# A change to a kernel

A Trainium2 kernel in raw Bass. Each change is traced through the code before it is run; then its result is given, and at the end why.

## The inputs

From the reference program:

~~~python
kernel_name = 'mk_adj_resnorm_d1_adj_r2_649efa'
_drawn_inputs = setup_inputs
def setup_inputs(seed: int=0):
    np.random.seed(seed)
    _w = jnp.asarray
    def _rec_inputs():
        import jax
        import jax.numpy as jnp
        _gk = jax.random.key(seed)
        x = -0.000929 + 1 * jax.random.normal(jax.random.fold_in(_gk, 1), (8192, 128), jnp.float32)
        _w = (1.0 + jnp.arange(8192, dtype=jnp.float32)) ** (-0.5)
        _w = _w / _w.mean()
        _pij = jnp.clip(0.00195312 * _w[:, None] * _w[None, :], 0.0, 1.0)
        _a = jax.random.uniform(jax.random.fold_in(_gk, 2), (8192, 8192)) < _pij
        _af = _a.astype(jnp.float32)
        adj = _af
        return (x, adj)
    x, adj = _rec_inputs()
    def _L0_gnn_setup():
        import jax, jax.numpy as jnp
        import numpy as np
        N, IN_DIM, OUT_DIM, HEADS = (2048, 128, 128, 4)
        D_K = OUT_DIM // HEADS
        NEG_SLOPE = 0.2
        key = jax.random.key(seed)
        k1, k2, k3, k4, k5 = jax.random.split(key, 5)
        H = jax.random.normal(k1, (N, IN_DIM), dtype=jnp.float32)
        A = jax.random.randint(k2, (N, N), 0, 2).astype(jnp.float32)
        W = jax.random.normal(k3, (OUT_DIM, IN_DIM), dtype=jnp.float32) * (1.0 / np.sqrt(IN_DIM))
        a_l = jax.random.normal(k4, (HEADS, D_K), dtype=jnp.float32) * 0.1
        a_r = jax.random.normal(k5, (HEADS, D_K), dtype=jnp.float32) * 0.1
        return {'H': H, 'A': A, 'W': W, 'a_l': a_l, 'a_r': a_r}
    _L0_gnn_all = _L0_gnn_setup()
    _L0_gnn_in = {k: v for k, v in _L0_gnn_all.items() if k in ('W', 'a_l', 'a_r')}
    del _L0_gnn_all
    return {'x': x, 'adj': adj, 'L0_gnn_W': _L0_gnn_in['W'], 'L0_gnn_a_l': _L0_gnn_in['a_l'], 'L0_gnn_a_r': _L0_gnn_in['a_r']}
def setup_inputs(seed=0):
    import zlib
    import numpy as np
    out = dict(_drawn_inputs(seed))
    spreads = {}
    factors = {}
    for name, (base, spread) in spreads.items():
        noise = np.random.default_rng([zlib.crc32(name.encode()), seed]).standard_normal(out[name].shape)
        drawn = base * np.exp(spread * noise) if base else spread * noise
        out[name] = jnp.asarray(drawn.astype(out[name].dtype))
    for name, factor in factors.items():
        out[name] = (out[name] * factor).astype(out[name].dtype)
    return out
~~~

## The kernel

This version passes the check below. Parts that the changes do not touch are left out, as marked.

~~~python
import numpy as np
import concourse.bass as bass
from concourse import mybir
from contextlib import ExitStack
def gat_kernel(nc, x, adj, W, a_l, a_r, out):
    fp32, bf16, fp8, i16, i32 = mybir.dt.float32, mybir.dt.bfloat16, mybir.dt.float8e4, mybir.dt.int16, mybir.dt.int32
    ALU, ACT, AX = mybir.AluOpType, mybir.ActivationFunctionType, mybir.AxisListType
    P = 128
    N, D = x.shape
    H, DK = a_l.shape
    SLOPE, EPS = 0.2, 1e-5
    NT = N // P
    SUB = 8
    HALF = SUB * P
    CHUNK = 2 * HALF
    NC = N // CHUNK
    JC = 2 * SUB
    STEPS = NT // 2
    BITS = 4
    QUADS = NT // BITS
    E = DK + 1
    S3 = 3 * E
    VW = 2 * S3
    WH = H * DK + 2 * H
    XG = NT // 4
    G = 8
    NG = NT // G
    EVERY_STEPS = STEPS // NG
    BIG = 2.0 ** 100
    BIT_VALUE = [2.0 ** -6, 2.0 ** -5, 2.0 ** -3, 2.0]
    FACTOR = [0.125 / v for v in BIT_VALUE]
    UNITS = [[(0, half, 2 * pair + u) for u in range(2)] for half in range(2) for pair in range(2)]
    UNITS += [[(c, u, h) for u in range(2)] for c in range(1, NC) for h in range(H)]
    PASSES = len(UNITS)
    JUST_MADE = 2
    Q = PASSES * STEPS
    WHERE = [(w, s) for w in range(PASSES) for s in range(STEPS)]
    def narrow(w):
        return UNITS[w][0][2] != UNITS[w][1][2]
    BLOCKS = [(0, half, m) for half in range(2) for m in range(QUADS)] + [(c, half, m) for c in range(1, NC) for m in range(QUADS) for half in range(2)]
    NB = len(BLOCKS)
# ... lines 42 to 56 stand in the diff
        return [(i, u) for i in range(2) for u in range(2)] if narrow(w) else [(i, None) for i in range(2)]
    def on_vector(q):
        w, s = WHERE[q]
# ... lines 60 to 77 stand in the diff
    IN_BANK = [PB] * (FIRST_BANKS + 1) + [PB - 1] * 3
    BANKS = len(IN_BANK)
    START = [sum(IN_BANK[:b]) for b in range(BANKS)]
    PLACE = [(b, k) for b in range(BANKS) for k in range(IN_BANK[b])]
    assert len(PLACE) == ITEMS
    ctx = ExitStack()
    with ctx:
        def sb(name, shape, dt):
            return ctx.enter_context(nc.sbuf_tensor(name, shape, dt))
        def sem(name):
            return ctx.enter_context(nc.semaphore(name))
# ... lines 89 to 94 left out
        cmask = sb("cmask", [P, CR, 2, 2, HALF], fp8)
        vring = sb("vring", [P, VR, 2, 2 * VW], bf16)
        rtab = sb("rtab", [P, NT, 2 * H], fp32)
        uu = sb("uu", [P, NC, 2, H, JC], fp32)
        identf = sb("identf", [P, P], fp32)
# ... lines 100 to 107 left out
        acc = sb("acc", [P, ITEMS, E], fp32)
# ... lines 109 to 111 left out
        wgt = sb("wgt", [P, ITEMS], fp32)
        st = sb("st", [P, JC, 6], fp32)
        mv = sb("mv", [P, JC, 2], fp32)
        epsc = sb("epsc", [P, 2 * JC], fp32)
        vrs = sb("vrs", [P, JC], fp32)
        nmr = sb("nmr", [P, JC], fp32)
# ... lines 118 to 121 left out
        pm = late[:, 0:ITEMS * DK].rearrange("p (i d) -> p i d", d=DK)
        ov, em = (late[:, (2 + k) * JC * DK:(3 + k) * JC * DK].rearrange("p (i d) -> p i d", d=DK) for k in range(2))
        zz = late[:, 4 * JC * DK:4 * JC * DK + JC * D].rearrange("p (j d) -> p j d", d=D)
# ... lines 125 to 131 left out
        lcols = small[:, 0:NT * H].rearrange("p (c n) -> p c n", c=NC)
        lrw = small[:, NT * H:2 * NT * H].rearrange("p (c h j) -> p c h j", h=H, j=JC)
        tl = small[:, 2 * NT * H:3 * NT * H].rearrange("p (c h j) -> p c h j", h=H, j=JC)
        um = small[:, 3 * NT * H:5 * NT * H].rearrange("p (b c n) -> p b c n", b=2, c=NC)
        dr = small[:, 5 * NT * H:6 * NT * H].rearrange("p (t h) -> p t h", h=H)
# ... lines 137 to 150 stand in the diff
        rmax1_done, rmax_done, rtab_done, dr_done = sem("rmax1_done"), sem("rmax_done"), sem("rtab_done"), sem("dr_done")
        vv_done, tl_done, um_done, uu_done = sem("vv_done"), sem("tl_done"), sem("um_done"), sem("uu_done")
        v_prod, v_hi, v_rest, v_mid, v_lo = (sem(s) for s in ("v_prod", "v_hi", "v_rest", "v_mid", "v_lo"))
        v_out = [sem(f"v_out{k}") for k in range(VS)]
        a_loaded = [sem("a_loaded0"), sem("a_loaded1")]
        tr_done, evac_done, pack_made, diag_done = sem("tr_done"), sem("evac_done"), sem("pack_made"), sem("diag_done")
        v_in = [sem(f"v_in{k}") for k in range(VR)]
        lrow_in, cmp_act, cmp_dve = [sem("lrow_in0"), sem("lrow_in1")], sem("cmp_act"), sem("cmp_dve")
        b_ready, c_ready, half_done, mm_done, bank_free = (sem(s) for s in ("b_ready", "c_ready", "half_done", "mm_done", "bank_free"))
# ... lines 160 to 165 stand in the diff
                eng.wait_ge(s, value)
        def rows_of(c, half):
            return slice(c * CHUNK + half * HALF, c * CHUNK + (half + 1) * HALF)
# ... lines 169 to 176 stand in the diff
                for part in parts:
                    rows = adj[rows_of(c, half), m * BITS * P:(m + 1) * BITS * P][part * HALF // 2:(part + 1) * HALF // 2]
                    sp.dma_start(abuf[:, n % 2, part * SUB // 2:(part + 1) * SUB // 2],
                                 rows.rearrange("(j p) m -> p j m", p=P)).then_inc(a_loaded[n % 2], 16)
            def store_l(c):
                sp.wait_ge(l_copied, c + 1)
                sp.dma_start(l_dram[c].rearrange("h j p -> (h j) p"), l_t[0:H * JC, c]).then_inc(l_stored, 16)
            def load_lrow(w):
                if w >= 2:
                    sp.wait_ge(cmp_act, (w - 1) * STEPS)
                    sp.wait_ge(cmp_dve, ON_VECTOR[(w - 1) * STEPS])
                c, half, h = UNITS[w][0]
                if narrow(w):
                    src = l_dram[c:c + 1, h:h + 2, half * SUB:(half + 1) * SUB].rearrange("o u j n -> o u (j n)").to_broadcast([P, 2, HALF])
                    sp.dma_start(lrow[:, w % 2], src).then_inc(lrow_in[w % 2], 16)
                else:
                    src = l_dram[c:c + 1, h].rearrange("o j n -> o (j n)").to_broadcast([P, CHUNK])
                    sp.dma_start(lrow[:, w % 2].rearrange("p u n -> p (u n)"), src).then_inc(lrow_in[w % 2], 16)
# ... lines 195 to 206 left out
            def store_v(n):
                h, g = 2 * (n // NG), n % NG
                sp.wait_ge(v_lo, n + 1)
                sp.dma_start(v_dram[h:h + 2, :, G * g:G * g + G].rearrange("u q t w -> q u (t w)"),
                             vt[:, n % VS].rearrange("q u t b e -> q u (t b e)")).then_inc(v_out[n % VS], 16)
            def as_bytes(rows, c, half, s):
                return rows[rows_of(c, half), :].rearrange("(j s w) d -> s w j d", s=2, w=P // 2)[s]
            def load_xr(c, half):
                for s in range(2):
                    sp.dma_start(zz[s::2, half * SUB:(half + 1) * SUB], as_bytes(x, c, half, s)).then_inc(xr_in, 16)
            def store_y(c, half, rows_done):
                sp.wait_ge(y_ready, rows_done)
                for s in range(2):
                    sp.dma_start(as_bytes(out, c, half, s), zz[s::2, half * SUB:(half + 1) * SUB]).then_inc(y_stored, 16)
            sp.dma_start(w_nat[:, :], W[:, :]).then_inc(w_in, 16)
            sp.dma_start(acol[:, 0:1], a_l.rearrange("h (k o) -> (h k) o", o=1)).then_inc(a_in, 16)
# ... lines 223 to 233 stand in the diff
            loaded, turned = 2, AHEAD
            for q in range(Q):
                w, s = WHERE[q]
                while loaded < NB and loaded - 1 <= turned:
                    load_block(loaded)
# ... lines 239 to 253 left out
                if w % 4 == 0 and w > 0:
                    c = w // 4
                    if s == 24:
                        for half in range(2):
                            if (c - 1, half) != (0, 0):
                                store_y(c - 1, half, ROWS_DONE[c + 1])
                    if s == 28:
                        sp.wait_ge(y_stored, 32 * 2 * c)
# ... lines 262 to 269 stand in the diff
            pe.wait_ge(consts, 1)
            pe.wait_ge(w_in, 16)
            nc.tensor.transpose(psum[:, BANKS - 1, 0:P], w_nat[:, :], identf[:, :]).then_inc(w_tr, 1)
            pe.wait_ge(ablk_done, 1)
# ... lines 274 to 283 stand in the diff
                wait(pe, wh_copied, 2 * (g - 1))
                wait(pe, lc_done, g - 1)
                for j in range(4):
                    last = nc.tensor.matmul(psum[:, 2 + 2 * (g % 2) + j // 2, (j % 2) * WH:(j % 2 + 1) * WH], x_t[:, g % 2, j], w_t[:, :],
                                            start=(j % 2 == 0), stop=True, skip_group_check=True)
# ... lines 289 to 298 stand in the diff
                pe.wait_ge(a_loaded[n % 2], 32 * (n // 2 + 1))
                wait(pe, evac_done, n)
                for k in range(BITS):
                    for j in range(SUB):
                        block_hi = abuf[:, n % 2, j, k * P:(k + 1) * P].bitcast(bf16)[:, 1::2]
                        last = nc.tensor.matmul(trp[:, j * P // 2:(j + 1) * P // 2], block_hi, pack[:, k], start=(k == 0 and j == 0), stop=True,
                                                skip_group_check=True)
                last.then_inc(tr_done, 1)
            for g in range(XG + 1):
                if g < XG:
                    turn_x(g)
                if g > 0:
# ... lines 311 to 324 stand in the diff
                def product(mask, u, j, b, values):
                    bank, at = PLACE[(b * 2 + u) * SUB + j]
                    opening = s == 0 and bank not in opened
                    if opening:
                        opened.add(bank)
                        wait(pe, bank_free, BANKS * (w - 1) + bank + 1)
# ... lines 331 to 342 left out
                else:
                    pe.wait_ge(v_in[q % VR], 16 * ((q - JUST_MADE * STEPS) // VR + 1))
                pe.wait_ge(b_ready, q + 1)
                for i, u, j in ORDER:
                    last = product(bmask[:, q % BR, u, i], u, j, 0, values(u, i, 0))
                last.then_inc(half_done, 1)
                for n in TURNED[q]:
                    turn_block(n)
                pe.wait_ge(c_ready, q + 1)
                for i, u, j in ORDER:
                    last = product(cmask[:, q % CR, u, i], u, j, 1, values(u, i, 1))
# ... lines 354 to 360 stand in the diff
        def _(act):
            def copy_wh(g):
                act.wait_ge(lc_done, g + 1)
                if g == 0:
                    act.wait_ge(ones_set, 4)
                for b in range(2):
                    at = G * (g // 2) + g % 2 + 4 * b
# ... lines 368 to 377 stand in the diff
                if c == 0 and half == 1:
                    act.wait_ge(uu_done, 2)
                    act.wait_ge(v_prod, NG + 1)
                if c == 1:
                    act.wait_ge(v_prod, JUST_MADE * NG)
                if c > 1:
                    act.wait_ge(c_ready, last_reader(c - 2, half, m) + 1)
                nc.scalar.copy(acache[:, c % 2, half, m].bitcast(i16), trp[:, :]).then_inc(evac_done, 1)
            def part(n, e, src, done):
                nc.scalar.copy(vt[:, n % VS].rearrange("p u t b e -> p (u t b) e")[:, :, e:e + E], src).then_inc(done, 1)
            def highest(n):
                act.wait_ge(v_prod, n + 1)
                if n >= VS:
                    act.wait_ge(v_out[n % VS], 16 * (n // VS))
                    act.wait_ge(mm_done, EVERY_STEPS * (n - VS + 1))
                part(n, 0, vf, v_hi)
            def middle(n):
                act.wait_ge(v_rest, n + 1)
                part(n, E, vr, v_mid)
            def compare(q):
# ... lines 398 to 405 stand in the diff
                for i, u in todo[:len(todo) - on_vector(q)]:
                    h = UNITS[w][u or 0][2]
                    if narrow(w):
                        to, rows = bmask[:, q % BR, u, i], lrow[:, w % 2, u]
                    else:
                        to, rows = bmask[:, q % BR, :, i], lrow[:, w % 2]
                    last = nc.scalar.activation(to, rows, ACT.Relu, bias=rtab[:, 2 * s + i, H + h:H + h + 1], scale=BIG, saturate=False)
# ... lines 413 to 438 stand in the diff
                w, s = WHERE[q]
                if q + AH < Q:
                    compare(q + AH)
# ... lines 442 to 444 left out
                if q == 2:
                    act.wait_ge(um_done, 1)
                    for b in range(2):
                        nc.scalar.activation(uu[:, :, b].rearrange("p c h j -> p c (h j)"), um[:, b], ACT.Exp).then_inc(uu_done, 1)
                if q % EVERY_STEPS == 1 and q // EVERY_STEPS + 1 < JUST_MADE * NG:
                    middle(q // EVERY_STEPS + 1)
                if q % EVERY_STEPS == 3 and q // EVERY_STEPS + 2 < JUST_MADE * NG:
                    highest(q // EVERY_STEPS + 2)
                if s == 5 and w > 0:
                    elu_exp(w - 1)
                for e, (done, js) in enumerate(FINISHED):
# ... lines 456 to 462 stand in the diff
            dve.wait_ge(a_in, 32)
            for h in range(H):
                last = nc.vector.tensor_copy(ablk[h * DK:(h + 1) * DK, h:h + H + 1:H], acol[h * DK:(h + 1) * DK, :])
            last.then_inc(ablk_done, 1)
            dve.wait_ge(w_tr, 1)
            nc.vector.tensor_copy(w_t[:, 0:H * DK], psum[:, BANKS - 1, 0:P]).then_inc(wt_done, 1)
            dve.wait_ge(wa_done, 1)
            nc.vector.tensor_copy(w_t[:, H * DK:WH], psum[:, BANKS - 2, 0:2 * H]).then_inc(wt_done, 1)
            dve.wait_ge(consts, 1)
            dve.wait_ge(fac_set, 2 * BITS)
            def make_pack(k):
                for s in range(2):
                    rows = slice(64 * s, 64 * s + 64)
                    nc.vector.tensor_scalar(pack[rows, k], identf[rows, rows], float(8 << k << 8 * s), None, ALU.mult)
                    last = nc.vector.tensor_scalar(diag[rows, k], identf[rows, rows], float(8 << k << 8 * s), None, ALU.mult)
                if k == BITS - 1:
                    last.then_inc(pack_made, 1)
            def copy_x(g):
# ... lines 481 to 483 left out
                nc.vector.tensor_tensor(x_t[:, g % 2], psum[:, g % 2, :].rearrange("p (t n) -> p t n", n=P), by_tile, ALU.mult).then_inc(x_copied, 1)
            def copy_scores(g):
# ... lines 486 to 489 left out
                to = sc.rearrange("p (g b t i) w -> p g i b t w", b=2, t=2, i=2)[:, g // 2, g % 2]
                nc.vector.tensor_tensor(to, both[:, :, :, H * DK:WH], by_tile.to_broadcast([P, 2, 2, 2 * H]), ALU.mult).then_inc(sc_done, 1)
                cols = lcols[:, g // 4].rearrange("p (h g b t) -> p g b t h", g=4, b=2, t=2)[:, g % 4]
                nc.vector.tensor_tensor(cols, both[:, :, :, H * DK:H * DK + H], by_tile.to_broadcast([P, 2, 2, H]), ALU.mult).then_inc(lc_done, 1)
            def copy_l(c):
# ... lines 495 to 500 stand in the diff
                if g > 0:
# ... lines 502 to 525 stand in the diff
                v5 = vf.rearrange("p (u t b) e -> p u t b e", u=2, b=2)
                for b in range(2):
                    vb = vv[:, G * g:G * g + G, h:h + 2, b].rearrange("p t (u o) -> p u t o", o=1).to_broadcast([P, 2, G, E])
                    last = nc.vector.tensor_tensor(v5[:, :, :, b], w4, vb, ALU.mult)
                last.then_inc(v_prod, 1)
            def rest(n):
                dst = vt[:, n % VS].rearrange("p u t b e -> p (u t b) e")
                dve.wait_ge(v_hi, n + 1)
                wait(dve, v_mid, n)
                wait(dve, v_lo, n)
                nc.vector.tensor_tensor(vr, vf, dst[:, :, 0:E], ALU.subtract).then_inc(v_rest, 1)
            def lowest(n):
                dst = vt[:, n % VS].rearrange("p u t b e -> p (u t b) e")
# ... lines 539 to 545 stand in the diff
                tl_c = tl.rearrange("p c h j -> p c (h j)")
                nc.vector.tensor_scalar(um[:, 0], tl_c, 1.0 - SLOPE, 0.0, ALU.mult, ALU.min)
                nc.vector.tensor_scalar(um[:, 1], tl_c, SLOPE - 1.0, 0.0, ALU.mult, ALU.min).then_inc(um_done, 1)
            def words(ap):
                return ap.bitcast(i32)
            def adj_words(q):
                w, s = WHERE[q]
                c, half, _ = UNITS[w][0]
# ... lines 554 to 560 left out
            def add_diagonal(c, k):
                half, m = k // 2, 4 * c + k
                dve.wait_ge(evac_done, BLOCK_NO[c, half, m] + 1)
                loops = words(acache[:, c % 2, half, m, k % 2 * 4 * P:(k % 2 + 1) * 4 * P])
                nc.vector.tensor_tensor(loops, loops, words(diag.rearrange("p k w -> p (k w)")), ALU.bitwise_or).then_inc(diag_done, 1)
            def compare(q):
                w, s = WHERE[q]
                if s == 0:
                    dve.wait_ge(lrow_in[w % 2], 16 * (w // 2 + 1))
                n = on_vector(q)
                if n == 0:
                    return
                wait(dve, half_done, q - BR + 1)
                wait(dve, c_ready, q - BR + 1)
                todo = compares(w)
                for i, u in todo[len(todo) - n:]:
                    h = UNITS[w][u or 0][2]
                    if narrow(w):
                        to, rows = bmask[:, q % BR, u, i], lrow[:, w % 2, u]
                    else:
                        to, rows = bmask[:, q % BR, :, i], lrow[:, w % 2]
                    last = nc.vector.tensor_scalar(to, rows, rtab[:, 2 * s + i, h:h + 1], None, ALU.is_ge, saturate=False)
                last.then_inc(cmp_dve, 1)
            def bit_of(q):
# ... lines 585 to 592 stand in the diff
                nc.vector.scalar_tensor_tensor(m, adj_words(q), bit_of(q), m, ALU.bitwise_and, ALU.bitwise_and).then_inc(b_ready, 1)
            def mask_c(q):
                dve.wait_ge(b_ready, q + 1)
                wait(dve, mm_done, q - CR + 1)
                nc.vector.scalar_tensor_tensor(mask_words(cmask[:, q % CR]), adj_words(q), bit_of(q), mask_words(bmask[:, q % BR]),
                                               ALU.bitwise_and, ALU.bitwise_xor).then_inc(c_ready, 1)
# ... lines 599 to 610 left out
            def weights(w, part):
                c, half, h = UNITS[w][0]
# ... lines 613 to 618 left out
                if part == 0:
                    dve.wait_ge(bank_free, BANKS * (w + 1))
                    if w == 0:
                        dve.wait_ge(uu_done, 2)
                    nc.vector.tensor_tensor(by_unit(dn[:, :]), by_unit(acc[:, :, DK]), u_w, ALU.mult).then_inc(dn_step, 1)
                if part == 1:
                    dve.wait_ge(dn_step, 4 * w + 1)
                    nc.vector.tensor_tensor(den[:, :], dn[:, 0:ITEMS // 2], dn[:, ITEMS // 2:ITEMS], ALU.add).then_inc(dn_step, 1)
                if part == 2:
                    dve.wait_ge(dn_step, 4 * w + 2)
                    nc.vector.reciprocal(rden[:, :], den[:, :]).then_inc(dn_step, 1)
                if part == 3:
# ... lines 631 to 667 stand in the diff
                    last.then_inc(st_done, 1)
            def moments(e):
                dve.wait_ge(st_done, e + 1)
                for j in FINISHED[e][1]:
                    last = nc.vector.bn_aggr(mv[:, j], st[:, j])
                last.then_inc(mv_ready, 1)
            def mean_part(e):
                js = FINISHED[e][1]
                dve.wait_ge(vrs_done, e + 1)
# ... lines 677 to 691 stand in the diff
                    weights(w - 1, 2)
                if s == 3 and w > 0:
# ... lines 694 to 702 stand in the diff
                    rest(q // EVERY_STEPS + 1)
                if q % EVERY_STEPS == 2:
                    if q // EVERY_STEPS + 1 < JUST_MADE * NG:
                        lowest(q // EVERY_STEPS + 1)
                    if q // EVERY_STEPS + 2 < JUST_MADE * NG:
# ... lines 708 to 711 left out
                if w == 1 and s in (12, 14):
                    add_diagonal(0, 2 + (s - 12) // 2)
# ... lines 714 to 720 stand in the diff
                if s == 2 and w > 0:
                    weights(w - 1, 3)
                if s == 3 and w > 0:
                    add_halves(w - 1)
# ... lines 725 to 728 left out
                for e, (done, js) in enumerate(FINISHED):
                    if w == done + 1:
# ... lines 731 to 735 left out
                        if s == 12:
                            mean_part(e)
            w = PASSES - 1
            take_first_sums(w)
# ... lines 740 to 754 stand in the diff
            nc.gpsimd.memset(identf[:, :], 0.0).then_inc(consts_zero, 1)
            pool.wait_ge(consts_zero, 2)
            nc.gpsimd.affine_select(out=identf[:, :], in_=identf[:, :], compare_op=ALU.not_equal, fill=1.0, base=0,
# ... lines 758 to 761 left out
            for k in range(BITS):
                for i in range(2):
                    column = wh[:, 2 * k + i::G].rearrange("p g (h e) -> p g h e", e=E)[:, :, :, DK]
                    last = nc.gpsimd.memset(column, FACTOR[k])
                last.then_inc(ones_set, 1)
            pool.wait_ge(rmax1_done, 1)
            nc.gpsimd.partition_all_reduce(rmax[:, :], rmax1[:, :], P, bass.bass_isa.ReduceOp.max).then_inc(rmax_done, 1)
# ... lines 769 to 775 stand in the diff
_INS = ['x', 'adj', 'L0_gnn_W', 'L0_gnn_a_l', 'L0_gnn_a_r']
_OUTS = [((8192, 128), 'float32')]
# ... lines 778 to 795 left out
~~~

## The check

Each version is built for the chip and then run in the instruction-level simulator with its race detector on. The run must end, and the outputs must be finite and agree with the reference within bounds. A version can fail by a data race, a semaphore race, a deadlock, NaN or inf, wrong values, a read of memory that it has not written, or a refusal by the build. The simulator fills memory that was never written with NaN and refuses most reads of bytes that still belong to an earlier tile. The race detector takes semaphore waits and drains, with what follows from them, as order. Queue order serves between TensorE's matmuls and transposes, except in the row-tile case below; on another engine it does not order a compute instruction's write after an earlier compute instruction's read, whatever the distance. It also counts as data races, when nothing orders them, two engines on one PSUM bank and 32-partition quadrant, reads included; two matmuls from different row tiles of one tiling mode into one bank and quadrant; and two Pool instructions in which different Q7 cores both read or both write the same 16 partitions, the cores being counted from each operand's start partition. A wait on an engine's compute instruction covers its earlier compute instructions. Most reads of SBUF or PSUM bytes last written under another tensor's name are refused, padding included.

## Change 1, to the kernel above

~~~diff
--- before.py
+++ after.py
@@ -42,15 +42,14 @@
     BLOCK_NO = {b: n for n, b in enumerate(BLOCKS)}
     AHEAD = 2
     FIRST_TURNS = {0: 2, 1: 3, 2: 4, 4: 5, 6: 6, 7: 7, 9: 8, 11: 9, 13: 10, 15: 11, 17: 12, 19: 13, 21: 14, 23: 15}
+    LATER_TURNS = [STEPS + n * 12 // 5 for n in range(3 * QUADS)] + [148 + n * 41 // 10 for n in range(NB - 4 * QUADS)]
     def turned_at(q):
         if q < STEPS:
             return [FIRST_TURNS[q]] if q in FIRST_TURNS else []
-        if q < 4 * STEPS:
-            return [] if q % 2 else [QUADS + (q - STEPS) // 2]
-        n = 4 * QUADS + (q - 4 * STEPS) // 4
-        return [n] if q % 4 == 1 and n < NB else []
+        return [n for n in range(QUADS, NB) if LATER_TURNS[n - QUADS] == q]
     TURNED = [turned_at(q) for q in range(Q)]
     assert [n for t in TURNED for n in t] == list(range(AHEAD, NB))
+    DIAGONALS = [(c, k // 2, 4 * c + k) for c in range(NC) for k in range(4)]
     def last_reader(c, half, m):
         return max(w * STEPS + 2 * EVERY_STEPS * (m // 2) // 2 + EVERY_STEPS - 1 for w in range(PASSES) if (c, half) in [u[:2] for u in UNITS[w]])
     def compares(w):
@@ -60,18 +59,20 @@
         if s % 4 == 3:
             return 0
         if w == 0:
-            return 2 if s % 2 == 0 else 1
+            return 0 if s < 2 else 2 if s % 2 == 0 and s % 8 != 6 else 1
         if w == 1:
             return 0 if s < 6 else (2 if s % 3 == 0 else 1)
         if narrow(w):
-            return 0 if s < 5 else 2
-        return 0 if s < 6 or s in (13, 22, 30) or (w % 4 == 0 and s in (8, 9, 10)) else 1
+            return 0 if s < 5 else 1 if s % 5 == 0 else 2
+        return 0 if s < 6 or s in (10, 17, 22, 29) or (w % 4 == 0 and s in (8, 9)) else 1
     ON_VECTOR = [0]
     for q in range(Q):
         ON_VECTOR.append(ON_VECTOR[q] + (on_vector(q) > 0))
-    FINISHED = [(1, range(0, SUB)), (3, range(SUB, JC))] + [(4 * c + 3, range(JC)) for c in range(1, NC)]
+    FINISHED = [(1, range(0, SUB)), (3, range(SUB, JC))] + [(4 * c + 3, range(JC)) for c in range(1, NC - 1)]
+    FINISHED += [(PASSES - 1, range(0, SUB)), (PASSES - 1, range(SUB, JC))]
+    HALVES = [slice(0, SUB), slice(SUB, JC)]
     ROWS_DONE = [sum(len(js) for _, js in FINISHED[:e]) for e in range(len(FINISHED) + 1)]
-    BR, CR, VR, VS, AH = 6, 3, 4, 3, 3
+    BR, CR, VR, VS, XS, AH = 6, 3, 4, 3, 6, 3
     ITEMS = 4 * SUB
     PB = 512 // S3
     FIRST_BANKS = ITEMS // 2 // PB
@@ -137,14 +138,14 @@
         sc = small[:, 6 * NT * H:8 * NT * H].rearrange("p (t w) -> p t w", w=2 * H)
         l_t = small[:, 8 * NT * H:10 * NT * H].rearrange("p (c n) -> p c n", n=P)
         assert 10 * NT * H <= WHOLE - NT * H * E - QUADS * HALF // 4
-        xs = cmask.rearrange("p s u i n -> p (s u i n)").bitcast(fp32)[:, 0:4 * 4 * P].rearrange("p (s j d) -> p s j d", s=4, d=P)
+        xs = cmask.rearrange("p s u i n -> p (s u i n)").bitcast(fp32).rearrange("p (s j d) -> p s j d", s=XS, d=P)
         x_t = bmask[:, BR - 1].rearrange("p u i n -> p (u i n)").bitcast(fp32).rearrange("p (s t n) -> p s t n", s=2, n=P)
         psum = ctx.enter_context(nc.psum_tensor("psum", [P, BANKS, 512], fp32))
         trp = ctx.enter_context(nc.psum_tensor("trp", [P, HALF // 2], fp32))
         consts_zero, consts, w_in, a_in = sem("consts_zero"), sem("consts"), sem("w_in"), sem("a_in")
         fac_set, ones_set = sem("fac_set"), sem("ones_set")
         w_tr, ablk_done, wa_done, wt_done = (sem(s) for s in ("w_tr", "ablk_done", "wa_done", "wt_done"))
-        x_in = [sem(f"x_in{s}") for s in range(4)]
+        x_in = [sem(f"x_in{s}") for s in range(XS)]
         x_tr, x_copied, wh_done, wh_copied = sem("x_tr"), sem("x_copied"), sem("wh_done"), sem("wh_copied")
         sc_done, lc_done = sem("sc_done"), sem("lc_done")
         l_tr, l_copied, l_stored, l_back, lrw_done = sem("l_tr"), sem("l_copied"), sem("l_stored"), sem("l_back"), sem("lrw_done")
@@ -160,6 +161,7 @@
         dn_step, pm_done, ov_done, mn_done, em_done = (sem(s) for s in ("dn_step", "pm_done", "ov_done", "mn_done", "em_done"))
         xr_in, z_done, o_done, st_done, mv_ready = (sem(s) for s in ("xr_in", "z_done", "o_done", "st_done", "mv_ready"))
         var_done, vrs_done, nmr_done, y_ready, y_stored = (sem(s) for s in ("var_done", "vrs_done", "nmr_done", "y_ready", "y_stored"))
+        last_rows = sem("last_rows")
         block = ctx.enter_context(nc.Block())
         def wait(eng, s, value):
             if not (isinstance(value, int) and value <= 0):
@@ -169,8 +171,8 @@
         @block.sync
         def _(sp):
             def load_x(g):
-                wait(sp, x_tr, g - 3)
-                sp.dma_start(xs[:, g % 4], x[g * 4 * P:(g + 1) * 4 * P, :].rearrange("(j p) d -> p j d", p=P)).then_inc(x_in[g % 4], 16)
+                wait(sp, x_tr, g - XS + 1)
+                sp.dma_start(xs[:, g % XS], x[g * 4 * P:(g + 1) * 4 * P, :].rearrange("(j p) d -> p j d", p=P)).then_inc(x_in[g % XS], 16)
             def load_block(n, parts=range(2)):
                 c, half, m = BLOCKS[n]
                 wait(sp, tr_done, n - 1)
@@ -223,11 +225,14 @@
             sp.dma_start(acol[:, 1:2], a_r.rearrange("h (k o) -> (h k) o", o=1)).then_inc(a_in, 16)
             for g in range(XG):
                 load_x(g)
-                if g in (5, 8, 11, 14):
-                    load_block((g - 5) // 6, [(g - 5) // 3 % 2])
-            store_l(0)
-            sp.wait_ge(l_stored, 16)
-            load_lrow(0)
+                if g in (8, 11, 14, 15):
+                    k = (8, 11, 14, 15).index(g)
+                    load_block(k // 2, [k % 2])
+                if g == 11:
+                    store_l(0)
+                if g == 13:
+                    sp.wait_ge(l_stored, 16)
+                    load_lrow(0)
             load_xr(0, 0)
             for c in range(1, NC):
                 store_l(c)
@@ -262,8 +267,9 @@
                         for half in range(2):
                             load_xr(c, half)
             assert loaded == NB
-            for half in range(2):
-                store_y(NC - 1, half, ROWS_DONE[-1])
+            store_y(NC - 1, 0, ROWS_DONE[-2])
+            sp.wait_ge(last_rows, SUB)
+            store_y(NC - 1, 1, ROWS_DONE[-2])
             sp.wait_ge(y_stored, 32 * 2 * NC)
         @block.tensor
         def _(pe):
@@ -274,10 +280,10 @@
             nc.tensor.matmul(psum[:, BANKS - 2, 0:2 * H], w_nat[:, :], ablk[:, :], start=True, stop=True).then_inc(wa_done, 1)
             pe.wait_ge(wt_done, 2)
             def turn_x(g):
-                pe.wait_ge(x_in[g % 4], 16 * (g // 4 + 1))
+                pe.wait_ge(x_in[g % XS], 16 * (g // XS + 1))
                 wait(pe, x_copied, g - 1)
                 for j in range(4):
-                    last = nc.tensor.transpose(psum[:, g % 2, j * P:(j + 1) * P], xs[:, g % 4, j], identf[:, :])
+                    last = nc.tensor.transpose(psum[:, g % 2, j * P:(j + 1) * P], xs[:, g % XS, j], identf[:, :])
                 last.then_inc(x_tr, 1)
             def project(g):
                 pe.wait_ge(x_copied, g + 1)
@@ -289,10 +295,9 @@
                 last.then_inc(wh_done, 1)
             def turn_l(c):
                 pe.wait_ge(lc_done, 4 * (c + 1))
-                wait(pe, lrw_done, c)
+                wait(pe, l_copied, c)
                 nc.tensor.transpose(psum[0:H * JC, BANKS - 1, 0:P], lcols[:, c], identf[:, :]).then_inc(l_tr, 1)
             def turn_l_back(c):
-                pe.wait_ge(l_copied, c + 1)
                 nc.tensor.transpose(psum[:, BANKS - 1, P + c * H * JC:P + (c + 1) * H * JC], l_t[0:H * JC, c],
                                     identf[0:H * JC, 0:H * JC]).then_inc(l_back, 1)
             def turn_block(n):
@@ -311,14 +316,13 @@
                     project(g - 1)
                 if g > 4 and g % 4 == 1:
                     turn_l(g // 4 - 1)
-                if g > 4 and g % 4 == 2:
-                    turn_l_back(g // 4 - 1)
-                if g == 13:
-                    pe.wait_ge(pack_made, 1)
-                    turn_block(0)
+            pe.wait_ge(pack_made, 1)
+            turn_block(0)
+            turn_l(NC - 1)
             turn_block(1)
-            turn_l(NC - 1)
-            turn_l_back(NC - 1)
+            pe.wait_ge(l_copied, NC)
+            for c in range(NC):
+                turn_l_back(c)
             def step(q):
                 w, s = WHERE[q]
                 opened = set()
@@ -354,7 +358,7 @@
                 last.then_inc(mm_done, 1)
             pe.wait_ge(wh_copied, 2 * XG)
             pe.wait_ge(lc_done, XG)
-            pe.wait_ge(lrw_done, NC)
+            pe.wait_ge(lrw_done, 1)
             for q in range(Q):
                 step(q)
         @block.scalar
@@ -368,10 +372,9 @@
                     both = psum[:, 2 + 2 * (g % 2) + b, 0:2 * WH].rearrange("p (t w) -> p t w", w=WH)[:, :, 0:H * DK]
                     nc.scalar.copy(wh[:, at:at + 3:2].rearrange("p t (h e) -> p t h e", e=E)[:, :, :, 0:DK],
                                    both.rearrange("p t (h d) -> p t h d", d=DK)).then_inc(wh_copied, 1)
-            def copy_l(c):
-                act.wait_ge(l_back, c + 1)
-                nc.scalar.copy(lrw[:, c].rearrange("p h j -> p (h j)"),
-                               psum[:, BANKS - 1, P + c * H * JC:P + (c + 1) * H * JC]).then_inc(lrw_done, 1)
+            def copy_l():
+                act.wait_ge(l_back, NC)
+                nc.scalar.copy(lrw.rearrange("p c h j -> p (c h j)"), psum[:, BANKS - 1, P:P + NC * H * JC]).then_inc(lrw_done, 1)
             def evacuate(n):
                 c, half, m = BLOCKS[n]
                 act.wait_ge(tr_done, n + 1)
@@ -398,8 +401,8 @@
                 w, s = WHERE[q]
                 if s == 0:
                     act.wait_ge(lrow_in[w % 2], 16 * (w // 2 + 1))
-                if q == 0:
-                    act.wait_ge(rtab_done, 1)
+                if q in (0, EVERY_STEPS):
+                    act.wait_ge(rtab_done, 1 if q == 0 else 2)
                 wait(act, half_done, q - BR + 1)
                 wait(act, c_ready, q - BR + 1)
                 todo = compares(w)
@@ -413,26 +416,25 @@
                 last.then_inc(cmp_act, 1)
             def elu_exp(w):
                 act.wait_ge(mn_done, w + 1)
-                nc.scalar.activation(em[:, :, :], em[:, :, :], ACT.Exp).then_inc(em_done, 1)
+                rows = slice(0, JC) if w < PASSES - 1 else HALVES[w - (PASSES - 1)]
+                nc.scalar.activation(em[:, rows], em[:, rows], ACT.Exp).then_inc(em_done, 1)
             def normalise(e, js):
                 act.wait_ge(nmr_done, e + 1)
                 for j in js:
                     nc.scalar.activation(zz[:, j], zz[:, j], ACT.Identity, bias=nmr[:, j:j + 1], scale=vrs[:, j:j + 1]).then_inc(y_ready, 1)
             for g in range(XG):
                 copy_wh(g)
-                if g > 4 and g % 4 == 2:
-                    copy_l(g // 4 - 1)
                 if g == 13:
-                    evacuate(0)
+                    compare(0)
             act.wait_ge(dr_done, 1)
             for b, scale in enumerate((1.0, SLOPE)):
                 nc.scalar.activation(vv[:, :, :, b], dr[:, :, :], ACT.Exp, scale=scale).then_inc(vv_done, 1)
-            copy_l(NC - 1)
+            evacuate(0)
             evacuate(1)
-            compare(0)
             highest(0)
+            copy_l()
+            middle(0)
             compare(1)
-            middle(0)
             compare(2)
             highest(1)
             for q in range(Q):
@@ -456,7 +458,8 @@
                     if w == done + 1 and 13 <= s < 13 + len(js) // 2:
                         normalise(e, js[2 * (s - 13):2 * (s - 13) + 2])
             elu_exp(PASSES - 1)
-            normalise(len(FINISHED) - 1, FINISHED[-1][1])
+            elu_exp(PASSES)
+            normalise(len(FINISHED) - 2, FINISHED[-2][1])
         @block.vector
         def _(dve):
             dve.wait_ge(consts_zero, 1)
@@ -495,6 +498,11 @@
                 dve.wait_ge(l_tr, c + 1)
                 nc.vector.tensor_copy(l_t[0:H * JC, c].rearrange("p (w s) -> p s w", s=2),
                                       psum[0:H * JC, BANKS - 1, 0:P].rearrange("p (s w) -> p s w", s=2)).then_inc(l_copied, 1)
+            def make_rtab(first, last):
+                dve.wait_ge(sc_done, XG if last == NT else 2)
+                r = sc[:, first:last, H:2 * H]
+                nc.vector.tensor_scalar(rtab[:, first:last, 0:H], r, -1.0, None, ALU.mult)
+                nc.vector.tensor_scalar(rtab[:, first:last, H:2 * H], r, BIG, None, ALU.mult).then_inc(rtab_done, 1)
             for g in range(XG + 1):
                 if g < XG:
                     copy_x(g)
@@ -502,24 +510,27 @@
                     copy_scores(g - 1)
                 if g > 4 and g % 4 == 1:
                     copy_l(g // 4 - 1)
+                if g == 2:
+                    make_rtab(0, G)
+                if g == 9:
+                    nc.vector.memset(epsc[:, 0:JC], EPS)
+                    nc.vector.memset(epsc[:, JC:2 * JC], -0.5)
                 if g % 2 == 1 and g < 2 * BITS:
                     make_pack(g // 2)
             dve.wait_ge(sc_done, XG)
             r_all = sc[:, :, H:2 * H]
             nc.vector.tensor_reduce(rmax1[:, :], r_all.rearrange("p t h -> p h t"), AX.X, ALU.max).then_inc(rmax1_done, 1)
-            nc.vector.tensor_scalar(rtab[:, :, 0:H], r_all, -1.0, None, ALU.mult)
-            nc.vector.tensor_scalar(rtab[:, :, H:2 * H], r_all, BIG, None, ALU.mult).then_inc(rtab_done, 1)
-            copy_l(NC - 1)
+            make_rtab(G, NT)
             dve.wait_ge(rmax_done, 1)
             r_top = rmax.rearrange("p (o h) -> p o h", o=1).to_broadcast([P, NT, H])
             nc.vector.tensor_tensor(dr[:, :, :], r_all, r_top, ALU.subtract).then_inc(dr_done, 1)
-            nc.vector.memset(epsc[:, 0:JC], EPS)
-            nc.vector.memset(epsc[:, JC:2 * JC], -0.5)
+            copy_l(NC - 1)
             def weigh(n):
                 h, g = 2 * (n // NG), n % NG
                 if n == 0:
-                    dve.wait_ge(wh_copied, 2 * XG)
                     dve.wait_ge(vv_done, 2)
+                if n < NG:
+                    dve.wait_ge(wh_copied, 4 * (g + 1))
                 wait(dve, v_rest, n)
                 wait(dve, v_hi, n)
                 w4 = wh[:, G * g:G * g + G, h * E:(h + 2) * E].rearrange("p t (u e) -> p u t e", e=E)
@@ -539,7 +550,7 @@
                 dve.wait_ge(v_mid, n + 1)
                 nc.vector.tensor_tensor(dst[:, :, 2 * E:S3], vr, dst[:, :, E:2 * E], ALU.subtract).then_inc(v_lo, 1)
             def make_uu_exponents():
-                dve.wait_ge(lrw_done, NC)
+                dve.wait_ge(lrw_done, 1)
                 top = rmax.rearrange("p (o h q) -> p o h q", o=1, q=1).to_broadcast([P, NC, H, JC])
                 nc.vector.tensor_tensor(tl, lrw, top, ALU.add).then_inc(tl_done, 1)
                 dve.wait_ge(tl_done, 1)
@@ -585,8 +596,14 @@
                 return (8 << WHERE[q][1] % BITS) * 0x01010101
             def mask_b(q):
                 w, s = WHERE[q]
-                for c, half, _ in UNITS[w]:
-                    dve.wait_ge(evac_done, BLOCK_NO[c, half, 2 * (s // EVERY_STEPS) + 1] + 1)
+                if s % EVERY_STEPS == 0:
+                    for c, half, _ in UNITS[w]:
+                        dve.wait_ge(evac_done, BLOCK_NO[c, half, 2 * (s // EVERY_STEPS) + 1] + 1)
+                if w in (0, 2) or w % 4 == 0:
+                    own = [(c, half, 2 * (s // EVERY_STEPS) + i) for c, half, _ in UNITS[w] for i in range(2)]
+                    loops = [DIAGONALS.index(b) for b in own if b in DIAGONALS]
+                    if loops:
+                        dve.wait_ge(diag_done, max(loops) + 1)
                 dve.wait_ge(cmp_act, q + 1)
                 wait(dve, cmp_dve, ON_VECTOR[q + 1])
                 m = mask_words(bmask[:, q % BR])
@@ -631,37 +648,48 @@
                     dve.wait_ge(dn_step, 4 * w + 3)
                     both = rden.rearrange("p (o u j) -> p o u j", o=1, j=SUB).to_broadcast([P, 2, 2, SUB])
                     nc.vector.tensor_tensor(by_unit(wgt[:, :]), u_w, both, ALU.mult).then_inc(dn_step, 1)
-            def weigh_sums(w):
-                dve.wait_ge(dn_step, 4 * w + 4)
-                nc.vector.tensor_tensor(pm[:, :], acc[:, :, 0:DK], wgt.rearrange("p (i o) -> p i o", o=1).to_broadcast([P, ITEMS, DK]),
-                                        ALU.mult).then_inc(pm_done, 1)
-            def add_halves(w):
-                dve.wait_ge(pm_done, w + 1)
-                nc.vector.tensor_tensor(ov[:, :], pm[:, 0:JC], pm[:, JC:ITEMS], ALU.add).then_inc(ov_done, 1)
-            def lower(w):
-                dve.wait_ge(ov_done, w + 1)
+            def rows_of_unit(u):
+                return slice(0, JC) if u is None else HALVES[u]
+            def weigh_sums(w, u=None):
+                if u is None:
+                    dve.wait_ge(dn_step, 4 * w + 4)
+                    nc.vector.tensor_tensor(pm[:, :], acc[:, :, 0:DK], wgt.rearrange("p (i o) -> p i o", o=1).to_broadcast([P, ITEMS, DK]),
+                                            ALU.mult).then_inc(pm_done, 1)
+                else:
+                    dve.wait_ge(dn_step, 4 * w + 4)
+                    to = pm.rearrange("p (b j) d -> p b j d", b=2)[:, :, HALVES[u]]
+                    sums = acc.rearrange("p (b j) e -> p b j e", b=2)[:, :, HALVES[u], 0:DK]
+                    by = wgt.rearrange("p (b j o) -> p b j o", b=2, o=1)[:, :, HALVES[u]].to_broadcast([P, 2, SUB, DK])
+                    nc.vector.tensor_tensor(to, sums, by, ALU.mult).then_inc(pm_done, 1)
+            def add_halves(w, u=None):
+                dve.wait_ge(pm_done, w + 1 + (u or 0))
+                rows = rows_of_unit(u)
+                nc.vector.tensor_tensor(ov[:, rows], pm[:, 0:JC][:, rows], pm[:, JC:ITEMS][:, rows], ALU.add).then_inc(ov_done, 1)
+            def lower(w, u=None):
+                dve.wait_ge(ov_done, w + 1 + (u or 0))
                 wait(dve, o_done, w)
-                nc.vector.tensor_scalar(em[:, :], ov[:, :], 0.0, None, ALU.min).then_inc(mn_done, 1)
-            def mine(w, ap):
+                rows = rows_of_unit(u)
+                nc.vector.tensor_scalar(em[:, rows], ov[:, rows], 0.0, None, ALU.min).then_inc(mn_done, 1)
+            def mine(w, ap, u):
                 c, half, h = UNITS[w][0]
                 if narrow(w):
-                    return [(zz[:, half * SUB:(half + 1) * SUB, (h + u) * DK:(h + u + 1) * DK], ap[:, u * SUB:(u + 1) * SUB]) for u in range(2)]
-                return [(zz[:, :, h * DK:(h + 1) * DK], ap[:, :])]
-            def residual(w):
-                dve.wait_ge(ov_done, w + 1)
+                    return [(zz[:, half * SUB:(half + 1) * SUB, (h + k) * DK:(h + k + 1) * DK], ap[:, k * SUB:(k + 1) * SUB]) for k in range(2)]
+                return [(zz[:, rows_of_unit(u), h * DK:(h + 1) * DK], ap[:, rows_of_unit(u)])]
+            def residual(w, u=None):
+                dve.wait_ge(ov_done, w + 1 + (u or 0))
                 dve.wait_ge(xr_in, 32 * (1 if w < 2 else 2 if w < 4 else 2 * (w // 4) + 2))
-                for z, o in mine(w, ov):
+                for z, o in mine(w, ov, u):
                     last = nc.vector.scalar_tensor_tensor(z, o, 0.0, z, ALU.max, ALU.add)
                 last.then_inc(z_done, 1)
-            def add_exp(w):
-                dve.wait_ge(em_done, w + 1)
-                dve.wait_ge(z_done, w + 1)
-                for z, e in mine(w, em):
+            def add_exp(w, u=None):
+                dve.wait_ge(em_done, w + 1 + (u or 0))
+                dve.wait_ge(z_done, w + 1 + (u or 0))
+                for z, e in mine(w, em, u):
                     last = nc.vector.scalar_tensor_tensor(z, e, -1.0, z, ALU.add, ALU.add)
                 last.then_inc(o_done, 1)
             def statistics(e, js):
                 w, every = FINISHED[e]
-                dve.wait_ge(o_done, w + 1)
+                dve.wait_ge(o_done, w + 1 + (e == len(FINISHED) - 1))
                 for j in js:
                     last = nc.vector.bn_stats(st[:, j], zz[:, j])
                 if js[-1] == every[-1]:
@@ -677,15 +705,19 @@
                 nc.vector.scalar_tensor_tensor(nmr[:, js[0]:js[-1] + 1], mv[:, js[0]:js[-1] + 1, 0], -1.0, vrs[:, js[0]:js[-1] + 1],
                                                ALU.mult, ALU.mult).then_inc(nmr_done, 1)
             weigh(0)
-            rest(0)
             add_diagonal(0, 0)
             add_diagonal(0, 1)
+            rest(0)
             compare(0)
+            mask_b(0)
             lowest(0)
+            compare(1)
+            mask_c(0)
             weigh(1)
             for q in range(Q):
                 w, s = WHERE[q]
-                mask_b(q)
+                if q + 1 < Q:
+                    mask_b(q + 1)
                 if s == 1 and w > 0:
                     weights(w - 1, 0)
                 if s == 2 and w > 0:
@@ -694,9 +726,10 @@
                     weigh_sums(w - 1)
                 if s == 4 and w > 0:
                     lower(w - 1)
-                if q + 1 < Q:
-                    compare(q + 1)
-                mask_c(q)
+                if q + 2 < Q:
+                    compare(q + 2)
+                if q > 0:
+                    mask_c(q)
                 if q == 1:
                     make_uu_exponents()
                 if q % EVERY_STEPS == 0 and q // EVERY_STEPS + 1 < JUST_MADE * NG:
@@ -714,7 +747,7 @@
                 if w > 0 and w % 4 == 0:
                     c = w // 4
                     for k in range(4):
-                        if s == 8 * c - 7 + 2 * (k // 2) + k % 2:
+                        if s == 8 * c - 7 + k:
                             add_diagonal(c, k)
                 if s == 1 and w > 0:
                     weights(w - 1, 1)
@@ -740,15 +773,26 @@
             take_last_sums(w)
             for part in range(4):
                 weights(w, part)
-            weigh_sums(w)
-            add_halves(w)
-            lower(w)
-            residual(w)
-            add_exp(w)
-            e = len(FINISHED) - 1
+            e = len(FINISHED) - 2
+            weigh_sums(w, 0)
+            add_halves(w, 0)
+            lower(w, 0)
+            weigh_sums(w, 1)
+            residual(w, 0)
+            add_halves(w, 1)
+            add_exp(w, 0)
+            lower(w, 1)
             statistics(e, FINISHED[e][1])
+            residual(w, 1)
             moments(e)
+            add_exp(w, 1)
+            statistics(e + 1, FINISHED[e + 1][1])
+            moments(e + 1)
             mean_part(e)
+            mean_part(e + 1)
+            dve.wait_ge(nmr_done, e + 2)
+            for j in FINISHED[e + 1][1]:
+                nc.vector.tensor_scalar(zz[:, j], zz[:, j], vrs[:, j:j + 1], nmr[:, j:j + 1], ALU.mult, ALU.add).then_inc(last_rows, 1)
         @block.gpsimd
         def _(pool):
             nc.gpsimd.memset(ablk[:, :], 0.0).then_inc(consts_zero, 1)
@@ -769,7 +813,7 @@
             for e, (done, js) in enumerate(FINISHED):
                 mine = vrs[:, js[0]:js[-1] + 1]
                 pool.wait_ge(mv_ready, e + 1)
-                wait(pool, y_ready, ROWS_DONE[e])
+                wait(pool, y_ready, ROWS_DONE[e - (e == len(FINISHED) - 1)])
                 nc.gpsimd.tensor_tensor(mine, mv[:, js[0]:js[-1] + 1, 1], epsc[:, 0:len(js)], ALU.add).then_inc(var_done, 1)
                 pool.wait_ge(var_done, e + 1)
                 nc.gpsimd.tensor_tensor(mine, mine, epsc[:, JC:JC + len(js)], ALU.pow).then_inc(vrs_done, 1)
~~~

### Trace

1. Hunks in order. Constants: NT=64, XG=16, NC=4, STEPS=32, QUADS=16, NG=8, EVERY_STEPS=4, PASSES=16, NB=128, BANKS=7, ITEMS=32.
- `LATER_TURNS` gives new steps for `turn_block` (tr_done, evac_done, trp); `DIAGONALS` is new.
- `on_vector` counts; `FINISHED` last entry split; `HALVES`; `XS`=6.
- `xs` covers all of `cmask`; six `x_in`; new `last_rows`.
- `load_x` ring of 6; block loads, `store_l(0)` and `load_lrow(0)` move into the x loop; final stores split.
- PE: `turn_l` waits `l_copied`; the `turn_l_back` calls move to the end (bank 6).
- ACT: one `copy_l`; `compare(0)` at g=13; `rtab_done` 1 or 2; `elu_exp` by halves.
- DVE: `make_rtab` in two parts; `epsc` memsets earlier; `weigh` waits; `mask_b` one step ahead with `diag_done`; `compare` two ahead; tail by halves.
- Pool: `y_ready` wait index.

2. `xs`. `cmask` is 3·2·2·1024 = 12288 bytes, 3072 fp32, which is 6·512, so j=4. `load_x(6)` reuses slot 0 and waits `x_tr>=1`; `load_x(15)` uses slot 3, waits `x_tr>=10`, the reader being `turn_x(9)`. PE waits 16·(g//6+1): g=15 gives 48 on `x_in3` (loads 3, 9, 15). Consistent. `mask_c(0)` overwrites `xs` after DVE has waited `sc_done>=16`, which follows all turns through `copy_x` and `project`; the waits in `copy_x` and `copy_scores` are in lines left out.

3. Turn schedule. First part: 48 values, 32..144 (47·12//5=112). Second part: 64 values, 148..406. Increasing, so the assert holds. Deadlines: block 16+m is first needed at pass 2 (q≥64+4(m//2)); block 31 turns at 32+36=68 and is needed at 92. Block 63 is (1,1,15), turned at 144, needed at 156. Pass 4 start needs blocks 32..35, turned by 32+19·12//5=77. Block 64=(2,0,0) turns at 148, and `evacuate` waits `c_ready` past `last_reader(0,0,0)`=35. Block 65 is half 1, reader 96+3=99. Block 95 turns at 148+127=275, needed at 284, masked one step early at 283. Block 96=(3,0,0) turns at 279 with reader 227; block 127 at 406, needed at 412. All deadlines are met. The ACT placement of `evacuate` in the loop is left out.

4. Early `compare(0)` on ACT at g=13. It writes `bmask[:,0]`, while `x_t` is `bmask[:,5]`, so they are disjoint. It waits `lrow_in0>=16` and `rtab_done>=1`. Is there a cycle? SP at g=11 runs `store_l(0)`, needing `l_copied>=1`: PE `turn_l(0)` at g=5 needs `lc_done>=4`, using x 0..4, already issued. `load_lrow(0)` follows at g=13. No cycle. `make_rtab(0,8)` waits `sc_done>=2` and reads `sc` tiles 0..7. With t = 8g'+4b+2t+i, groups 0 and 1 write exactly tiles 0..7, and `copy_scores(1)` is issued at g=2 before it. `compare(q)` reads `rtab[2s+i]`: q≤3 gives tiles ≤7, and q=4 waits for 2.

5. DVE's own reads of `rtab`. `on_vector(0)`=`on_vector(1)`=0; q=2 gives 2. `compare(0)` waits `lrow_in0` before returning, which covers the `lrow` read. `compare(2)` runs after `mask_b(0)` waited `cmp_act>=1`, which follows ACT's `rtab_done>=1`. DVE `compare(4)` reads tile 9 at q=2, written by `make_rtab(8,64)`. `weigh(0)` waited `vv_done>=2`, after ACT's `dr_done`; the `dr` instruction follows `make_rtab` on DVE, and a wait covers earlier instructions. Closed by `dr_done`.

6. Bank 6. `turn_l(c)` writes after `l_copied>=c`, the previous DVE read. `copy_l(c)` waits `l_tr`. `turn_l(0)` follows `wt_done>=2`. The four `turn_l_back` follow `l_copied>=4`. They read `l_t[0:64]` and `identf[0:64]`, the same row tile for all four. `turn_l(3)` finished before `l_copied` reached 4. ACT's `copy_l` waits `l_back>=4` and reads columns 128..384. PE steps wait `lrw_done>=1`. Cycle test: `turn_block(1)` needs `evac_done>=1`; ACT `evacuate(0)` follows `dr_done`, which needs `sc_done>=16` and Pool, none behind `turn_block(1)`. `turn_block(0)` needs `a_loaded0>=32` from g=8 and 11. `highest(0)` needs `weigh(0)`, after DVE `copy_l(3)` and `turn_l(3)`, which precedes `turn_block(1)`. No cycle.

7. `epsc`. Memsets at g=9 on DVE; Pool reads after `mv_ready`, a later DVE instruction. Ordered.

8. `weigh(n)` waits `wh_copied>=4(g+1)`: groups 2g and 2g+1 fill tiles 8g..8g+7, two increments each. The ones columns follow ACT's `ones_set>=4`. Sound.

9. Prologue order. DVE: `add_diagonal(0,0)` needs evac 1, `(0,1)` needs evac 2, `rest(0)` needs `v_hi`, `mask_b(0)` needs `cmp_act>=1` and `diag_done>=2` (own blocks m=0,1), `lowest(0)` needs `middle(0)`. ACT `middle(0)` follows `copy_l` and needs `rest(0)`. `mask_b(1)` needs ACT `compare(1)`, which follows `middle(0)`. `highest(1)` needs `weigh(1)`, which waits `v_rest`, `v_hi` 1. All are satisfiable.

10. `diag_done` counts. Pass 2: own blocks (0,1,2),(0,1,3) at s=4..7 need 4; both adds are issued at w=1, s=12,14. `add_diagonal(0,2)` needs block 18, turned at 36. For c=1, m=4,5 (half 0) at s=8..11 need 6; m=6,7 (half 1) need 8. Adds are at s=1..4, and `mask_b` for s=8 is issued at s=7. c=3: adds at s=17..20, first need at s=24; `add_diagonal(3,3)` needs (3,1,15)=127, turned at 406, but is issued at q=384+20=404.

11. Does that deadlock? In iteration q=404 DVE issues `mask_b(405)`, `mask_c(404)`, then `add_diagonal(3,3)` with `dve.wait_ge(evac_done, BLOCK_NO[c, half, m] + 1)`. BLOCK_NO = 32+64+15·2+1 = 127, so it needs 128. Recheck the turn: index 127−16=111, second part n=63, 148+2583//10=148+258=406. PE runs `turn_block(127)` in `step(406)`, after `pe.wait_ge(b_ready, 407)`. Before that, `step(405)` waits `c_ready>=406`. `mask_c(405)` and `mask_b(406)` are issued in DVE iteration 405, behind the blocked wait. The Trainium skill, Advanced Engine Details and Errata, has an engine instruction wait for its semaphore, and the skill's PSUM page calls the Vector queue strict FIFO. DVE waits for evac 128, evac needs `tr_done>=128`, and PE waits on DVE. The cycle is closed in printed lines. In the passing code block 127 turned at 128+63·4+1=381, well before.

12. Earlier chunks. `add_diagonal(3,2)`: (3,1,14)=125, n=61, turn 148+250=398, issued at 403, which passes. c=2: adds at q=265..268; (2,1,11)=64+23=87, n=23, turn 242, which passes. c=1: (1,1,7)=47 turns at 106. Only k=3, c=3 fails.

13. Earlier races from masking ahead. `mask_b(q+1)` writes slot (q+1)%6 after `cmp_act` and `cmp_dve`; ACT's compare waited `half_done` and `c_ready` for the prior use. Dropped `evac_done` waits for s%4≠0 are covered by the earlier wait on the same engine, and passes reuse already evacuated blocks. `mask_c(q)` waits `b_ready`. DVE `compare(q+2)` at s=30 waits `lrow_in` for the next pass; the SP placement of that load is left out.

14. Tail. The split tail (`last_rows`, `elu_exp(PASSES)`, Pool index) lies after q=511 and would not be reached. `ROWS_DONE[c+1]` for c≤3 keeps its values.

15. Forecast. No earlier fault was found in the printed lines. The cycle of step 11 holds on every schedule: DVE should stall at q=404 on `evac_done>=128` while PE stalls in `step(405)` on `c_ready>=406`. A race near the unseen `lrow` loads is only possible and ranks below. A deadlock is expected.

Verdict before the run: it deadlocks (chance of passing: 3 in 100).

### Result

The version deadlocked.

~~~text
DeadlockException: Deadlock detected!
simulate(): machine quiescent with 41 timeline(s) still parked — deadlock:
  core 0 I-1265: parked on SemWait { wait: SyncWait { sync_type: semaphore, id: 160, ant_name: Some("mm_done"), wait_mode: sem_ge_imm, wait_value: Some(406), wait_reg: None }, receive_overhead_ns: 0 }
  core 0 I-33296: parked on SemWait { wait: SyncWait { sync_type: semaphore, id: 158, ant_name: Some("c_ready"), wait_mode: sem_ge_imm, wait_value: Some(406), wait_reg: None }, receive_overhead_ns: 29 }
~~~

## Trying a fix

Step 11 found it. The second printed wait, `c_ready` at 406, fits PE in `step(405)`; the first, `mm_done` at 406, needs that step's end. The list is cut, without `evac_done`. A repair must turn block 127 before q=404; slope 41/10 in `LATER_TURNS` misses that.

~~~diff
--- before.py
+++ after.py
@@ -43,5 +43,5 @@
     AHEAD = 2
     FIRST_TURNS = {0: 2, 1: 3, 2: 4, 4: 5, 6: 6, 7: 7, 9: 8, 11: 9, 13: 10, 15: 11, 17: 12, 19: 13, 21: 14, 23: 15}
-    LATER_TURNS = [STEPS + n * 12 // 5 for n in range(3 * QUADS)] + [148 + n * 41 // 10 for n in range(NB - 4 * QUADS)]
+    LATER_TURNS = [STEPS + n * 12 // 5 for n in range(3 * QUADS)] + [148 + n * 4 for n in range(NB - 4 * QUADS)]
     def turned_at(q):
         if q < STEPS:
~~~

Block 127 now turns at 148+63*4=400, and `add_diagonal(3, 3)` waits for it at q=404, so `evac_done` can reach 128 without `mask_c(405)`. Blocks stay in order, one per turning step, and acache's earlier readers are long finished: block 96 turns at 276, past reader 227. The risk is the tail after q=405, which the deadlock hid: split row halves, `last_rows` and the Pool wait. Its printed counts look consistent, so a pass is likelier. Chance of passing: 82 in 100.

The patched version passed the check.

The pass confirms that turning block 127 at 400 breaks the cycle and that the split tail runs clean; the patched version was not run on a chip. The patch cures the fault, giving up the 41/10 spacing. "must turn block 127 before q=404" is too strict: by the printed order `step(405)` reaches its turn before `c_ready`, and a later `add_diagonal(3, 3)` would also do. `evacuate`'s placement, left out, was assumed.

## Why change 1 failed

A producer's count has to be reachable without anything queued behind the wait for it. That rule comes from the in-order queues: the VectorE wait in `add_diagonal(3, 3)` holds back the masks that TensorE needs to reach the turn. The passing kernel had the same wait at the same step, but turned block 127 at 128+63·4+1 = 381. The counts can never be met, so a chip would hang too.

The trace in hindsight. The forecast was right, by the real cause; steps 10 and 11 decided it and hold. Step 3 was false in closing with "All deadlines are met": it counted only the masks, giving block 127 until 412, while `add_diagonal(3, 3)` needs that block at q = 404. For the same reason blocks 18 and 19 are first needed in pass 1, not pass 2. Step 10 corrected this. Step 1 was false in saying that the block loads move into the x loop: they already stood in it, and the change moves them from g = 5, 8, 11, 14 to g = 8, 11, 14, 15. Step 2 rested on left-out waits in `copy_x` and `copy_scores`, step 3 on the unprinted placement of `evacuate`, step 13 on the unprinted `lrow` loads. The patched version keeps those lines and the split tail of step 14, and its pass settles those doubts for the simulator.

To carry over. When a change retimes a producer schedule such as `LATER_TURNS`, recompute the producer step for every consumer wait on that count, including side consumers like `add_diagonal`, and check for each wait that the producer reaches its count without anything that the waiting engine issues behind that wait.
